# A change to a kernel

A Trainium2 kernel in raw Bass. Each change is traced through the code before it is run; then its result is given, and at the end why.

## The inputs

The reference program's inputs, by name, type and shape:

~~~text
L0_attn_hidden_states: float32 [1, 2048, 128]
L0_attn_Wq: float32 [128, 128]
L0_attn_Wk: float32 [128, 128]
L0_attn_Wv: float32 [128, 128]
L0_attn_Wg: float32 [128, 128]
L0_attn_Wo: float32 [128, 128]
L0_attn_lepe_w: float32 [128, 1, 5]
L0_attn_lepe_b: float32 [128]
L0_ffn_Wqkv: float32 [6, 128, 3072]
L0_ffn_q_scale: float32 [6, 64]
L0_ffn_k_scale: float32 [6, 64]
L0_ffn_Wo: float32 [6, 1024, 128]
L0_ffn_ln_g: float32 [6, 128]
L0_ffn_ln_b: float32 [6, 128]
L0_ffn_W1: float32 [6, 128, 682]
L0_ffn_b1: float32 [6, 682]
L0_ffn_W2: float32 [6, 341, 128]
L0_ffn_b2: float32 [6, 128]
~~~

## The kernel

This version passes the check below. Parts that the changes do not touch are left out, as marked.

~~~python
from contextlib import ExitStack
import concourse.bass as bass
import numpy as np
from concourse import mybir
F32 = mybir.dt.float32
F32R = mybir.dt.float32r
BF16 = mybir.dt.bfloat16
ALU = mybir.AluOpType
ACT = mybir.ActivationFunctionType
AX = mybir.AxisListType
P = 128
S = 2048
D = 128
T = 256
G = S // T
C = T // P
NCH = S // P
T1 = 512
G1 = S // T1
C1 = T1 // P
W = 32
NW = P // W
DEPTH = 6
N = DEPTH * G
H = 16
DH = 64
HALF = DH // 2
HQ = 4
HP = H // 2
INNER = H * DH
F = 341
FT = [(0, 128), (128, 128), (256, 85)]
KEYS = 2 * W
H1, DK = 8, 16
KLEPE = 5
NEG = -1e25
TINY = 1e-24
LN_EPS = 1e-5
QK_SCALE = 8.0
LG, LB, B1A, B1G, B2 = 0, 1, 2, 5, 8
VB, KB, QB = 0, 1, 2
HIGH = ("whv_done", "whk_done", "whq_done")
LOW = ("wlv_done", "wlk_done", "wlq_done")
PTB, WO, NORM, FF = 4, 5, 6, 7
SCHEDULE = """a_vs0 a_v0 a_vs1 b_lnq a_sqy0 a_sqx0 b_rcq a_v1 a_mx0 a_rot0 a_x0 a_my0 b_sub0 b_rq w_h1 b_scale0 a_sqy1
    b_max0 c_xs b_exp0 a_mx1 a_rot1 a_y0 c_xb b_nrm0 c_zsq a_sqx1 a_halo a_xs+1 a_my1 c_rs b_sum0 b_s0 b_scale1
    a_lnk b_rqt b_s1 a_sqy2 a_x1 b_pto0 b_sub1 c_zh a_rh a_y1 c_wo c_zl b_s2 c_mu b_s3 c_var a_norm0 a_x2 b_pto1
    a_rl a_rck a_y2 b_pt0 b_exp1 a_rot2 a_sqx2 b_max1 b_oto0 c_zn a_mx2 a_my2 b_sum1 c_gelu0 b_pt1 b_att0 b_nrm1
    b_att1 c_h0 w_l0 a_sp0 a_rot3 a_kn0 w_h0 a_xh+1 a_sp1 b_wo a_kn1 a_xl+1 a_x3 a_sqy3 b_pto2 a_y3 b_pt2 c_hm0
    c_h1 a_mx3 a_my3 w_l1 b_att2 c_hm1 c_gelu1 b_xb a_sqx3 b_pt3 c_h2 b_pto3 c_hm2 a_norm1 c_gelu2 b_att3 c_wh
    c_wl w_h2 c_fin c_down w_l2 b_oto1""".split()
LAG = {"w": 0, "a": 0, "b": 1, "c": 2}
EARLY = """a_xs0 a_xh0 a_xl0 a_halo0 a_v0 a_vs0 a_v1 a_vs1 a_x0 a_y0 a_mx0 a_my0 a_sqy0 a_sqx0 a_rot0
    a_x1 a_y1 a_mx1 a_my1 a_sqy1 a_sqx1 a_rot1 a_norm0 a_sum0 a_rck0 a_lnk0 a_rh0 a_rl0 a_sp0 a_sp1 a_kn0 a_kn1""".split()
def part(token):
    name, plus = (token[:-2], 1) if token.endswith("+1") else (token, 0)
    return name.rstrip("0123456789"), int(name[-1]) if name[-1].isdigit() else 0, LAG[token[0]] - plus
def run(parts, tail):
    for it in range(-1, N + 2):
        for name, i, lag in map(part, SCHEDULE):
            early = it == lag and name + str(i) in EARLY
            if name in parts and 0 <= it - lag < N and not early:
                parts[name](it - lag, i)
        if it >= N:
            for g in range(G - 2) if it == N else (G - 2, G - 1):
                tail(g)
def constants():
    f32 = np.float32
    t = np.arange(S, dtype=f32)
    half = np.arange(0, DH, 2, dtype=f32)
    inv_freq = (f32(1.0) / f32(10000.0) ** (half / f32(DH))).astype(f32)
    freqs = (t[:, None] * inv_freq[None, :]).astype(f32)
    base = ((half + f32(0.4 * DH)) / f32(1.4 * DH)).astype(f32)
    scale = (base[None, :] ** ((t - S // 2) / (W // 2)).astype(f32)[:, None]).astype(f32)
    cos, sin = np.cos(freqs), np.sin(freqs)
    per_token = [cos * scale, sin * scale, cos / scale, sin / scale]
    rope = np.stack([np.concatenate([a.T] * HQ, 0) for a in per_token], 1).astype(f32)
    rope = np.ascontiguousarray(rope.reshape(P, 4, G, T).transpose(2, 0, 1, 3))
    both = lambda a: np.concatenate([a, a], 1)
    inv1 = (f32(1.0) / f32(10000.0) ** (np.arange(0, DK, 2, dtype=f32) / f32(DK))).astype(f32)
    fr1 = (t[:, None] * inv1[None, :]).astype(f32)
    c1, s1 = both(np.cos(fr1)), both(np.sin(fr1))
    s1[:, :DK // 2] *= -1
    rope1 = np.stack([c1, s1], 1).astype(f32).reshape(NCH, P, 2, DK).transpose(1, 0, 2, 3)
    a = np.arange(P) % W
    kk = np.arange(KEYS)
    seen = (kk[None, :] >= a[:, None]) & (kk[None, :] <= a[:, None] + W)
    first = seen & ~((np.arange(P)[:, None] < W) & (kk[None, :] < W))
    mask = np.where(np.stack([first, seen, np.roll(first, W, 0)], 1), 0.0, NEG)
    ind = np.zeros((P, W), f32)
    sel = np.zeros((P, HQ, P), f32)
    for hq in range(HQ):
        ind[hq * W:(hq + 1) * W, hq] = 1
        for q in range(HQ):
            sel[W * q + hq, q, hq * W:(hq + 1) * W] = 1
# ... lines 96 to 105 left out
def program(nc, a):
    with ExitStack() as ctx:
        def sb(name, shape, dt=F32):
            return ctx.enter_context(nc.sbuf_tensor(name, shape, dt))
        def sem(name):
            return ctx.enter_context(nc.semaphore(name))
        ps = ctx.enter_context(nc.psum_tensor("ps", [P, 8, 512], F32))
        XA = sb("XA", [P, 1 + S])
        XB = sb("XB", [P, 1 + 2 * T])
# ... lines 115 to 122 left out
        vecc = sb("vecc", [P, 2, 9])
        Kt = sb("Kt", [P, 2, HQ, T])
        Kb = sb("Kb", [P, HP, T])
        Kh = sb("Kh", [P, HP, W])
        Qtb = sb("Qtb", [P, 2, 2, HQ, T])
        UV = sb("UV", [P, 2, 4, 2 * T])
        sq = sb("sq", [P, 2, 2, 2 * T])
        xs = sb("xs", [P, T])
        xh = sb("xh", [P, 2, T], F32R)
        xl = sb("xl", [P, 2, T], F32R)
        raw = sb("raw", [P, 3 * INNER])
        w1raw = sb("w1raw", [P, 2 * F])
        Vs = sb("Vs", [P, 2, C, 512])
        V2 = sb("V2", [P, 2, 4 * C, 512])
        E = sb("E", [P, C, HP, 2, KEYS])
        PT = sb("PT", [P, HP, P])
        OT = sb("OT", [P, C, HP, P])
        R = sb("R", [P, 2, T])
        Rh = sb("Rh", [P, T], F32R)
        Rl = sb("Rl", [P, T], F32R)
        rq = sb("rq", [P, C, HQ, HQ])
        mx = sb("mx", [P, C, H])
        rs = sb("rs", [P, C, H])
        ri = sb("ri", [P, C, H])
        zs = sb("zs", [P, T])
        zr = sb("zr", [P, T])
        zh = sb("zh", [P, T], F32R)
        zl = sb("zl", [P, T], F32R)
        hid = sb("hid", [P, 3, T])
        mask = sb("mask", [P, 3, KEYS], BF16)
        identb = sb("identb", [P, P], BF16)
        ident = sb("ident", [P, P])
        ind = sb("ind", [P, W])
        sel = sb("sel", [P, HQ, P], F32R)
        mean = sb("mean", [P, P])
        cen = sb("cen", [P, P])
        ln256 = sb("ln256", [P, 1])
        eps = sb("eps", [P, 1])
        zq = hid[:, 0, :]
        hf = D // 2
        V2flat = V2[:, :, :, :].rearrange("p a w n -> p (a w n)")
        xt = V2flat[:, 0:S].rearrange("p (c n) -> p c n", c=NCH)
        xn = V2flat[:, S:2 * S].rearrange("p (c n) -> p c n", c=NCH)
        wc = V2flat[:, 2 * S:2 * S + KLEPE * D].rearrange("p (i n) -> p i n", i=KLEPE)
        lrow = V2flat[:, 2 * S + KLEPE * D:2 * S + 2 * KLEPE * D].rearrange("p (i n) -> p i n", i=KLEPE)
        xr = raw[:, 0:S].rearrange("p (c n) -> p c n", c=NCH)
        Qt = Qtb[:, 0, :, :, :]
        Qb = Qtb[:, 1, :, :, :].rearrange("p h j t -> p (h j) t")
        Qflat = Qtb[:, :, :, :, :].rearrange("p a h j t -> p (a h j t)")
        qT = Qflat[:, 0:S]
        wb = Qflat[:, S:S + 5 * P]
        kvs = Qflat[:, S + 5 * P:S + 6 * P]
        ksb = Qflat[:, S + 6 * P:S + 7 * P]
        blk = Qflat[:, S + 7 * P:S + 8 * P]
        lw = Qflat[:, S + 8 * P:S + 8 * P + KLEPE + 1]
        ksum = Qflat[:, S + 8 * P + 8:S + 8 * P + 9]
        vsum = Qflat[:, S + 8 * P + 9:S + 8 * P + 10]
        xsum = Qflat[:, S + 8 * P + 10:S + 8 * P + 11]
        seq = Qflat[:, S + 8 * P + 11:S + 8 * P + 12]
        rope1 = rope[:, 1, :, :].rearrange("p i t -> p (i t)")[:, 0:NCH * 2 * DK].rearrange("p (c a n) -> p c a n", c=NCH, a=2)
        stats = E[:, 0, 0:4, :, :].rearrange("p j r n -> p (j r n)")[:, 0:6 * NCH].rearrange("p (c n) -> p c n", c=NCH)
        mv = E[:, 0, 4:8, :, :].rearrange("p j r n -> p (j r n)")[:, 0:2 * NCH].rearrange("p (c n) -> p c n", c=NCH)
        rstd1 = OT[:, 0, 0, 0:NCH]
        Eflat = E[:, :, :, :, :].rearrange("p c j r k -> p (c j r k)")
        den, mix = Eflat[:, 0:T1], Eflat[:, T1:2 * T1]
        o1 = [Eflat[:, (2 + i) * T1:(3 + i) * T1] for i in range(2)]
        sqf = sq[:, :, :, :].rearrange("p a b n -> p (a b) n")
        Kst = Kt[:, :, :, :].rearrange("p h q t -> p (h q) t")
        SEMS = """const_in x_in b1_in scratch_out out_done
            bn_done mv_done rs1_done xn_done xT_done qkv1_done u1_done qk1_done v1_done kv_done kvs_done
            qT_done xsum_done wc_done dn_done nm_done cp_done gt_done dv_done rd_done t1_done t2_done o1_done y1_done x1_done memset_done pool_set sel_done
            tab_in w_in w1_in veca_in wo_in w2_in vecc_in whv_done whk_done whq_done wlv_done wlk_done wlq_done w1h_done w1l_done xa_done xs_done xh_done xl_done
            vproj_done vs_done v2_in v2_halo k_in q_in proj_done sq_done mul_done rot_done norm_done rc_done ln_done r_done
            rh_done rl_done rkb_done khat_done k_halo rqt_done rq_done s_done e_done m_done sub_done p_done rs_done
            ri_done pt_done pts_done pn_done o_done ots_done wo_done xb_done cb_done z_act mu_done
            zsq_done var_done zln_done rstd_done zn_done zb_done zh_done zl_done h_done gelu_done hm_done w2_done
            fin_done fin_sum""".split()
        s = {name: sem(name) for name in SEMS}
        block = ctx.enter_context(nc.Block())
        @block.sync
        def _(e):
            e.dma_start(xt, a["x"].rearrange("(c p) n -> p c n", p=P)).then_inc(s["x_in"], 16)
            for dst, src in ((ident[:, :], a["c_ident"]), (Kst[:, 0:3, P:P + KEYS], a["c_mask"]),
                             (ind[:, :], a["c_ind"]), (Kst[:, 0:HQ, 0:P], a["c_sel"])):
                e.dma_start(dst, src).then_inc(s["const_in"], 16)
            for i, name in enumerate(("Wq", "Wk", "Wv", "Wg", "Wo")):
                e.dma_start(wb[:, i * P:(i + 1) * P], a[name]).then_inc(s["b1_in"], 16)
            e.dma_start(blk, a["c_blk"]).then_inc(s["b1_in"], 16)
            e.dma_start(lw, a["lepe"]).then_inc(s["b1_in"], 16)
            e.dma_start(lrow, a["lrow"]).then_inc(s["b1_in"], 16)
            e.dma_start(rope1, a["c_rope1"]).then_inc(s["b1_in"], 16)
            def weights_a(l):
                if l:
                    for low in LOW:
                        e.wait_ge(s[low], l)
                    e.wait_ge(s["mul_done"], (l - 1) * G * 16)
                e.dma_start(raw[:, :], a["Wqkv"][l]).then_inc(s["w_in"], 16)
                e.dma_start(veca[:, l % 2, :], a["veca"][l]).then_inc(s["veca_in"], 16)
            def weights_b(l):
                if l:
                    e.wait_ge(s["wo_done"], l * G * C)
                e.dma_start(wo[:, :, :], a["Wo2"][l]).then_inc(s["wo_in"], 16)
            def weights_c(l):
                if l:
                    e.wait_ge(s["w1l_done"], l)
                    e.wait_ge(s["xa_done"], l * G)
                e.dma_start(w1raw[:, :], a["W1"][l]).then_inc(s["w1_in"], 16)
                e.dma_start(vecc[:, l % 2, :], a["vecc"][l]).then_inc(s["vecc_in"], 16)
            def weights_d(l):
                if l:
                    e.wait_ge(s["w2_done"], l * G)
                e.dma_start(w2[:, :, :], a["W2"][l]).then_inc(s["w2_in"], 16)
            def tables(m):
                if m:
                    e.wait_ge(s["tab_in"], m * 16)
                if m == 1:
                    e.wait_ge(s["u1_done"], 3 * NCH)
                if m >= 2:
                    e.wait_ge(s["mul_done"], (m - 1) * 16)
                e.dma_start(rope[:, m % 2, :, :], a["c_rope"][m % G]).then_inc(s["tab_in"], 16)
            def windows(m):
                e.wait_ge(s["vs_done"], m * 4 + 4)
                if m:
                    e.wait_ge(s["v2_halo"], m * 32)
                if m >= 2:
                    e.wait_ge(s["o_done"], (m - 1) * C)
                for r in range(2):
                    for w in range(NW):
                        e.dma_start(V2[r * DH + W:(r + 1) * DH, m % 2, C * w:C * w + C, :],
                                    Vs[w * W:(w + 1) * W, r, :, :]).then_inc(s["v2_in"], 16)
                    for w in range(NW - 1):
                        e.dma_start(V2[r * DH:r * DH + W, m % 2, C * w + C:C * w + 2 * C, :],
                                    Vs[w * W:(w + 1) * W, r, :, :]).then_inc(s["v2_in"], 16)
                    e.dma_start(V2[r * DH:r * DH + W, m % 2, 1, :], Vs[P - W:P, r, 0, :]).then_inc(s["v2_in"], 16)
            def halo(m):
                e.wait_ge(s["v2_in"], (m + 1) * 256)
                if m:
                    e.wait_ge(s["o_done"], (m - 1) * C + 1)
                for r in range(2):
                    e.dma_start(V2[r * DH:r * DH + W, 1 - m % 2, 0, :],
                                V2[r * DH + W:(r + 1) * DH, m % 2, 4 * C - 1, :]).then_inc(s["v2_halo"], 16)
            def keys(m):
                e.wait_ge(s["khat_done"], m * 2 + 2)
                e.wait_ge(s["k_halo"], m + 1)
                if m:
                    e.wait_ge(s["s_done"], m * C)
                for hq in range(HQ):
                    for half in range(2):
                        p0, j0 = hq // 2 * DH + half * W, hq % 2 * HQ
                        e.dma_start(Kb[p0:p0 + W, j0:j0 + HQ, :],
                                    Kt[hq * W:(hq + 1) * W, half, :, :]).then_inc(s["k_in"], 16)
            def queries(m):
                e.wait_ge(s["rot_done"], m * 8 + 8)
                if m:
                    e.wait_ge(s["s_done"], m * C)
                for hq in range(HQ):
                    for half in range(2):
                        p0, j0 = hq // 2 * DH + half * W, hq % 2 * HQ
                        e.dma_start(Qb[p0:p0 + W, j0:j0 + HQ, :],
                                    Qt[hq * W:(hq + 1) * W, half, :, :]).then_inc(s["q_in"], 16)
            weights_a(0)
            weights_b(0)
            weights_c(0)
            weights_d(0)
            tables(0)
            tables(1)
            keys(0)
            e.wait_ge(s["x1_done"], G1)
            e.dma_start(a["scratch"].rearrange("(c p) n -> p c n", p=P), xt).then_inc(s["scratch_out"], 16)
            e.wait_ge(s["scratch_out"], 16)
            for m in range(N):
                l, g = m // G, m % G
                if 0 < m < N - 1:
                    tables(m + 1)
                if g == 1 and l:
                    weights_b(l)
                if g == 2 and l:
                    weights_d(l)
                windows(m)
                if m:
                    keys(m)
                queries(m)
                halo(m)
                if g == 0 and l + 1 < DEPTH:
                    weights_a(l + 1)
                if g == 2 and l + 1 < DEPTH:
                    weights_c(l + 1)
            for low in LOW:
                e.wait_ge(s[low], DEPTH)
            e.dma_start(xr, a["scratch"].rearrange("(c p) n -> p c n", p=P)).then_inc(s["scratch_out"], 16)
            out = a["out"].rearrange("(c p) n -> p c n", p=P)
            for g in range(G):
                e.wait_ge(s["fin_sum"], g + 1)
                e.dma_start(out[:, g * C:(g + 1) * C, :], xr[:, g * C:(g + 1) * C, :]).then_inc(s["out_done"], 16)
            e.wait_ge(s["out_done"], 16 * G)
        @block.tensor
        def _(e):
            def mm(out, lhsT, rhs, start=True, stop=True, **kw):
                return e.matmul(out, lhsT, rhs, start=start, stop=stop, **kw)
            def mm3(out, hi, lo, mh, ml, start=True, stop=True):
                mm(out, hi, mh, start, False)
                mm(out, lo, mh, False, False)
                return mm(out, hi, ml, False, stop)
            e.wait_ge(s["const_in"], 64)
            e.wait_ge(s["memset_done"], 5)
            for g in range(G1):
                for c in range(C1):
                    e.wait_ge(s["xn_done"], g * C1 + c + 1)
                    ins = e.transpose(ps[:, g, c * P:(c + 1) * P], xn[:, g * C1 + c, :], ident[:, :])
                ins.then_inc(s["xT_done"], 1)
            e.wait_ge(s["b1_in"], 16 * 9)
            def kv_sums(c):
                e.wait_ge(s["qk1_done"], c + 1)
                e.wait_ge(s["v1_done"], c + 1)
                b = c % 2
                k_t = UV[:, b, 1, P:2 * P]
                mm(ps[:, 2, 0:P + 1], k_t, sqf[:, b, 0:P + 1], c == 0, c == NCH - 1)
                if c >= 4 and c % 2 == 0:
                    e.wait_ge(s["qT_done"], c // 2 - 1)
                e.transpose(ps[:, 4 + (c // 2) % 2, (c % 2) * P:(c % 2 + 1) * P], UV[:, b, 1, 0:P],
                            ident[:, :]).then_inc(s["kv_done"], 1)
            e.wait_ge(s["xa_done"], G)
            for c in range(NCH):
                if c >= 2:
                    e.wait_ge(s["u1_done"], 3 * (c - 1))
# ... lines 348 to 350 left out
                if c >= 1:
                    kv_sums(c - 1)
            kv_sums(NCH - 1)
            e.wait_ge(s["xsum_done"], 1)
            mm(ps[:, 2, P + 1:P + 2], wb[:, 2 * P:3 * P], xsum).then_inc(s["kv_done"], 1)
            e.wait_ge(s["u1_done"], 3 * NCH)
            e.wait_ge(s["v1_done"], NCH)
            def a_v(m, c):
                xs = slice(c * P, (c + 1) * P)
                if c == 0:
                    e.wait_ge(s["xl_done"], m + 1)
                if c == 0 and m % G == 0:
                    e.wait_ge(s["wlv_done"], m // G + 1)
                for r in range(2):
                    if c == 1:
                        e.wait_ge(s["vs_done"], m * 4 + r + 1)
                    elif m and r == 0:
                        e.wait_ge(s["sq_done"], m * 8)
                    elif m:
                        e.wait_ge(s["mul_done"], m * 16)
                    cols = slice(VB * INNER + r * 512, VB * INNER + (r + 1) * 512)
                    mm3(ps[:, r, :], xh[:, m % 2, xs], xl[:, m % 2, xs], wh[:, cols], wl[:, cols]).then_inc(s["vproj_done"], 1)
            def project(m, p, half):
                for i in range(2):
                    c0 = (KB if p < 2 else QB) * INNER + half * 512 + (2 * (p % 2) + i) * P
                    ins = mm3(ps[:, half, i * T:(i + 1) * T], wh[:, c0:c0 + P], wl[:, c0:c0 + P], xh[:, m % 2, :],
                              xl[:, m % 2, :])
                ins.then_inc(s["proj_done"], 1)
            def a_x(m, p):
                if p % 2 == 0 and m % G == 0:
                    e.wait_ge(s[LOW[KB + p // 2]], m // G + 1)
                if p == 0:
                    e.wait_ge(s["vs_done"], m * 4 + 3)
                elif p == (3 if m else 2):
                    e.wait_ge(s["khat_done"], m * 2 + 1)
                else:
                    e.wait_ge(s["sq_done"], m * 8 + 2 * p)
                project(m, p, 0)
            def a_y(m, p):
                if p == 0:
                    e.wait_ge(s["vs_done"], m * 4 + 4)
                elif p == (3 if m else 2):
                    e.wait_ge(s["khat_done"], m * 2 + 2)
                else:
                    e.wait_ge(s["mul_done"], m * 16 + 4 * p)
                project(m, p, 1)
# ... lines 397 to 408 left out
            def a_sp(m, b):
                e.wait_ge(s["rl_done"], m + 1)
                if b == 0:
                    e.wait_ge(s["sq_done"], m * 8 + (6 if m else 4))
                else:
                    e.wait_ge(s["mul_done"], m * 16 + (12 if m else 8))
                for i in range(2):
                    out = ps[:, b, i * T:(i + 1) * T]
                    mm(out, sel[:, 2 * b + i, :], Rh[:, :], True, False)
                    ins = mm(out, sel[:, 2 * b + i, :], Rl[:, :], False, True)
                ins.then_inc(s["rkb_done"], 1)
            def b_rqt(n, _):
                e.wait_ge(s["r_done"], n * 2 + 2)
                for c in range(C):
                    ins = e.transpose(ps[:, NORM, T + c * P:T + (c + 1) * P], R[:, 1, c * P:(c + 1) * P], ident[:, :])
                ins.then_inc(s["rqt_done"], 1)
            def b_s(n, i):
                c, heads = i // 2, range(i % 2 * HQ, i % 2 * HQ + HQ)
                if n == 0 and i == 0:
                    e.wait_ge(s["x1_done"], G1)
                chosen = 0 if n % G == 0 and c == 0 else 1
                if i % 2 == 0:
# ... lines 431 to 497 left out
            def b_wo(n, _):
                out_proj(n, 0)
            def c_wo(j, _):
                out_proj(j, 1)
            def c_mu(j, _):
                e.wait_ge(s["z_act"], j * 2 + 2)
                mm(ps[:, WO, 0:T], cen[:, :], zs[:, :]).then_inc(s["mu_done"], 1)
            def c_var(j, _):
                e.wait_ge(s["zsq_done"], j + 1)
                mm(ps[:, WO, T:2 * T], mean[:, :], zq[:, :]).then_inc(s["var_done"], 1)
# ... lines 508 to 520 left out
            def c_down(j, _):
                e.wait_ge(s["hm_done"], j * 3 + 3)
                if j % G == 0:
                    e.wait_ge(s["w2_in"], j // G * 16 + 16)
                for i, (_, width) in enumerate(FT):
                    ins = mm(ps[:, FF, 0:T], w2[0:width, i, :], hid[0:width, i, :], i == 0, i == 2)
                ins.then_inc(s["w2_done"], 1)
# ... lines 528 to 530 left out
                    e.wait_ge(s["fin_sum"], g - 1)
                else:
                    e.wait_ge(s["sq_done"], N * 8)
                    e.wait_ge(s["mul_done"], N * 16)
                for c in range(C):
                    ins = e.transpose(ps[:, g % 2, c * P:(c + 1) * P], XA[:, 1 + g * T + c * P:1 + g * T + (c + 1) * P],
                                      ident[:, :])
                ins.then_inc(s["fin_done"], 1)
            def tokens_of(g):
                return slice(1 + g * T1, 1 + (g + 1) * T1)
            def m_sums(g):
                e.wait_ge(s["kvs_done"], 4)
                e.wait_ge(s["qT_done"], NCH // 2)
                if g:
                    e.wait_ge(s["dv_done"], g)
                mm(ps[:, 2, :], ksb, qT[:, g * T1:(g + 1) * T1]).then_inc(s["dn_done"], 1)
                if g:
                    e.wait_ge(s["t1_done"], g)
                mm(ps[:, 5, :], kvs, qT[:, g * T1:(g + 1) * T1]).then_inc(s["nm_done"], 1)
            def m_conv(g):
                e.wait_ge(s["wc_done"], 1)
                if g:
                    e.wait_ge(s["t2_done"], g)
                for k, i in enumerate((2, 0, 1, 3, 4)):
                    lo, hi = max(0, 2 - i - g * T1), min(T1, S + 2 - i - g * T1)
                    x0 = 1 + g * T1 + i - 2
                    ins = mm(ps[:, 3, lo:hi], wc[:, i, :], XA[:, x0 + lo:x0 + hi], k == 0, k == KLEPE - 1,
                             skip_group_check=True)
                ins.then_inc(s["cp_done"], 1)
            def m_gate(g):
                if g:
                    e.wait_ge(s["o1_done"], g)
                mm(ps[:, 4, :], wb[:, 3 * P:4 * P], XA[:, tokens_of(g)]).then_inc(s["gt_done"], 1)
            def m_out(g):
                e.wait_ge(s["o1_done"], g + 1)
                if g:
                    e.wait_ge(s["x1_done"], g)
                for c in range(C1):
                    ins = mm(ps[:, 7, c * P:(c + 1) * P], o1[g % 2][:, c * P:(c + 1) * P], wb[:, 4 * P:5 * P])
                ins.then_inc(s["y1_done"], 1)
            a_v(0, 0)
            m_conv(0)
            m_sums(0)
            a_v(0, 1)
            m_gate(0)
            m_sums(1)
            a_x(0, 0)
            a_y(0, 0)
            m_out(0)
            m_conv(1)
            m_gate(1)
            m_sums(2)
            a_x(0, 1)
            a_y(0, 1)
            m_out(1)
            m_conv(2)
            m_gate(2)
            m_sums(3)
            a_norm(0, 0)
            m_out(2)
            m_conv(3)
            e.wait_ge(s["sel_done"], 4)
            a_sp(0, 0)
            a_sp(0, 1)
            m_gate(3)
            m_out(3)
            run({"a_v": a_v, "a_x": a_x, "a_y": a_y, "a_norm": a_norm, "a_sp": a_sp, "b_rqt": b_rqt, "b_s": b_s, "b_pt": b_pt,
                 "b_att": b_att, "b_wo": b_wo, "c_wo": c_wo, "c_mu": c_mu, "c_var": c_var, "c_h": c_h,
                 "c_down": c_down}, tail)
        @block.vector
        def _(e):
            e.memset(mean[:, :], 1.0 / D).then_inc(s["memset_done"], 1)
            e.memset(XA[:, 0:1], 0.0).then_inc(s["memset_done"], 1)
            e.memset(XB[:, 0:1], 0.0).then_inc(s["memset_done"], 1)
            e.memset(sqf[:, 0:2, P:P + 1], 1.0).then_inc(s["memset_done"], 1)
            e.memset(seq, float(S)).then_inc(s["memset_done"], 1)
            e.wait_ge(s["x_in"], 16)
            for c in range(NCH):
                e.bn_stats(stats[:, c, :], xt[:, c, :]).then_inc(s["bn_done"], 1)
            for c in range(NCH):
                e.wait_ge(s["bn_done"], c + 1)
                e.bn_aggr(mv[:, c, :], stats[:, c, :]).then_inc(s["mv_done"], 1)
            e.wait_ge(s["mv_done"], NCH)
            e.tensor_scalar(rstd1, mv[:, :, 1], LN_EPS, None, ALU.add).then_inc(s["mv_done"], 1)
            e.wait_ge(s["rs1_done"], 2)
            for c in range(NCH):
                e.tensor_scalar(xn[:, c, :], xt[:, c, :], mv[:, c, 0:1], rstd1[:, c:c + 1], ALU.subtract,
                                ALU.mult).then_inc(s["xn_done"], 1)
            e.wait_ge(s["const_in"], 64)
            e.tensor_copy(sel[:, :, :], Kst[:, 0:HQ, 0:P]).then_inc(s["sel_done"], 1)
            e.tensor_copy(mask[:, :, :], Kst[:, 0:3, P:P + KEYS]).then_inc(s["sel_done"], 1)
            e.tensor_copy(identb[:, :], ident[:, :]).then_inc(s["sel_done"], 1)
            e.tensor_scalar(cen[:, :], ident[:, :], -1.0 / D, None, ALU.add).then_inc(s["sel_done"], 1)
            for g in range(G1):
                e.wait_ge(s["xT_done"], g + 1)
                e.tensor_copy(XA[:, 1 + g * T1:1 + (g + 1) * T1], ps[:, g, :]).then_inc(s["xa_done"], 2)
            e.wait_ge(s["b1_in"], 16 * 9)
            hd = DK // 2
            for c in range(NCH):
                e.wait_ge(s["qkv1_done"], c + 1)
                if c >= 2:
                    e.wait_ge(s["qk1_done"], c - 1)
                src = ps[:, c % 2, 0:2 * P].rearrange("p (h d) -> p h d", d=DK)
                u = UV[:, c % 2, 0, 0:2 * P].rearrange("p (h d) -> p h d", d=DK)
                v = UV[:, c % 2, 0, 2 * P:4 * P].rearrange("p (h d) -> p h d", d=DK)
                tab = lambda i, d0, d1: rope1[:, c, i:i + 1, d0:d1].broadcast_to([P, 2 * H1, d1 - d0])
                e.tensor_tensor(u, src, tab(0, 0, DK), ALU.mult).then_inc(s["u1_done"], 1)
# ... lines 638 to 642 left out
                e.tensor_tensor(UV[:, c % 2, 1, 0:2 * P], UV[:, c % 2, 0, 0:2 * P], UV[:, c % 2, 0, 2 * P:4 * P],
                                ALU.add).then_inc(s["qk1_done"], 1)
            e.wait_ge(s["kv_done"], NCH + 1)
            e.tensor_scalar(ksum, ps[:, 2, P:P + 1], float(DK) ** -0.5, None, ALU.mult).then_inc(s["kvs_done"], 1)
            e.tensor_copy(vsum, ps[:, 2, P + 1:P + 2]).then_inc(s["kvs_done"], 1)
# ... lines 648 to 650 left out
            def m_ratio(g):
                e.wait_ge(s["dv_done"], g + 1)
                e.reciprocal(den, den).then_inc(s["rd_done"], 1)
                e.wait_ge(s["nm_done"], g + 1)
                e.wait_ge(s["rd_done"], g + 1)
                e.scalar_tensor_tensor(mix, ps[:, 5, :], vsum, den, ALU.add, ALU.mult).then_inc(s["t1_done"], 1)
            def m_mix(g):
                e.wait_ge(s["cp_done"], g + 1)
                e.wait_ge(s["t1_done"], g + 1)
                e.scalar_tensor_tensor(mix, ps[:, 3, :], lw[:, KLEPE:KLEPE + 1], mix, ALU.add, ALU.add).then_inc(s["t2_done"], 1)
                e.wait_ge(s["gt_done"], g + 1)
                e.wait_ge(s["t2_done"], g + 1)
                if g >= 2:
                    e.wait_ge(s["y1_done"], g - 1)
                e.tensor_tensor(o1[g % 2], ps[:, 4, :], mix, ALU.mult).then_inc(s["o1_done"], 1)
            def m_add(g):
                e.wait_ge(s["y1_done"], g + 1)
                xg = xt[:, g * C1:(g + 1) * C1, :]
                e.tensor_tensor(xg, ps[:, 7, :].rearrange("p (c n) -> p c n", c=C1), xg, ALU.add).then_inc(s["x1_done"], 1)
            def multiply(m, p, half):
                side, l = p // 2, m // G
                for i in range(2):
                    slot, table = ((0, 0), (1, 1), (2, 1), (3, 0))[2 * half + i]
                    t0 = (2 if side == 0 else 0) + table
                    e.scalar_tensor_tensor(UV[:, p % 2, slot, :].rearrange("p (i t) -> p i t", i=2),
# ... lines 676 to 678 left out
                                           ALU.mult).then_inc(s["mul_done"], 1)
            def a_mx(m, p):
                if p == 0:
                    e.wait_ge(s["tab_in"], m * 16 + 16)
                if p == 0 and m % G == 0:
                    e.wait_ge(s["veca_in"], m // G * 16 + 16)
                if m or p >= 2:
                    e.wait_ge(s["rot_done"], m * 8 + 2 * p - 2)
                e.wait_ge(s["proj_done"], m * 8 + 2 * p + 1)
                multiply(m, p, 0)
            def a_my(m, p):
                e.wait_ge(s["sq_done"], m * 8 + 2 * p + 1)
                multiply(m, p, 1)
            def clamp(step, side):
                e.wait_ge(s["norm_done"], step * 2 + side + 1)
                if step and side == 0:
                    e.wait_ge(s["rl_done"], step)
                elif step:
                    e.wait_ge(s["rqt_done"], step)
                e.tensor_scalar(R[:, side, :], ps[:, NORM, side * T:(side + 1) * T], TINY, None,
                                ALU.max).then_inc(s["rc_done"], 1)
            def a_rck(m, _):
                clamp(m, 0)
            def b_rcq(n, _):
                clamp(n, 1)
            def a_kn(m, b):
                e.wait_ge(s["rkb_done"], m * 2 + b + 1)
                e.wait_ge(s["rot_done"], m * 8 + 2 * b + 2)
                k = Kt[:, :, 2 * b:2 * b + 2, :]
                r = ps[:, b:b + 1, :].rearrange("p o (i t) -> p o i t", i=2)
                e.tensor_tensor(k, r.broadcast_to([P, 2, 2, T]), k, ALU.mult).then_inc(s["khat_done"], 1)
            def b_rq(n, _):
                e.wait_ge(s["rqt_done"], n + 1)
                rqt = ps[:, NORM, T:T + C * P].rearrange("p (c q r) -> p c r q", c=C, q=HQ)
                e.tensor_scalar(rq[:, :, :, :], rqt[:, :, 0:HQ, :], QK_SCALE, None, ALU.mult).then_inc(s["rq_done"], 1)
            def heads(x):
                return x.rearrange("p j r k -> p (j r) k")
# ... lines 716 to 724 left out
            def b_max(n, c):
                e.wait_ge(s["e_done"], n * C + c + 1)
                e.tensor_reduce(mx[:, c], heads(E[:, c]), AX.X, ALU.max).then_inc(s["m_done"], 1)
            def b_sum(n, c):
                e.wait_ge(s["p_done"], n * C + c + 1)
                e.tensor_reduce(rs[:, c], heads(E[:, c]), AX.X, ALU.add).then_inc(s["rs_done"], 1)
                e.wait_ge(s["rs_done"], n * C + c + 1)
                e.reciprocal(ri[:, c], rs[:, c]).then_inc(s["ri_done"], 1)
# ... lines 733 to 742 left out
            def b_xb(n, _):
                residual(n, 0)
            def c_xb(j, _):
                residual(j, 1)
            def c_zn(j, _):
                e.wait_ge(s["rstd_done"], j + 1)
                if j % G == 0:
                    e.wait_ge(s["vecc_in"], j // G * 16 + 16)
                e.scalar_tensor_tensor(zs[:, :], ps[:, WO, 0:T], vecc[:, j // G % 2, LG:LG + 1], zr[:, :], ALU.mult,
                                       ALU.mult).then_inc(s["zn_done"], 1)
            def c_hm(j, i):
                width = FT[i][1]
                e.wait_ge(s["gelu_done"], j * 3 + i + 1)
                e.scalar_tensor_tensor(hid[0:width, i, :], ps[0:width, FF, T:2 * T],
                                       vecc[0:width, j // G % 2, B1A + i:B1A + i + 1], hid[0:width, i, :], ALU.add,
                                       ALU.mult).then_inc(s["hm_done"], 1)
            def c_fin(j, _):
                e.wait_ge(s["w2_done"], j + 1)
                e.wait_ge(s["xs_done"], min(j + 2, N) * 2)
                x0 = 1 + j % 2 * T
                e.scalar_tensor_tensor(XA[:, j % G * T + 1:j % G * T + T + 1], ps[:, FF, 0:T],
                                       vecc[:, j // G % 2, B2:B2 + 1], XB[:, x0:x0 + T], ALU.add,
                                       ALU.add).then_inc(s["xa_done"], 1)
            def tail(g):
                e.wait_ge(s["scratch_out"], 32)
                e.wait_ge(s["fin_done"], g + 1)
                xg = xr[:, g * C:(g + 1) * C, :]
                e.tensor_tensor(xg, ps[:, g % 2, 0:T].rearrange("p (c n) -> p c n", c=C), xg, ALU.add).then_inc(s["fin_sum"], 1)
            m_ratio(0)
            m_mix(0)
            m_ratio(1)
            a_mx(0, 0)
            a_my(0, 0)
            m_add(0)
            m_mix(1)
            m_ratio(2)
            a_mx(0, 1)
            a_my(0, 1)
            m_add(1)
            m_mix(2)
            m_ratio(3)
            a_rck(0, 0)
            m_add(2)
            a_kn(0, 0)
            a_kn(0, 1)
            m_mix(3)
            m_add(3)
            run({"a_mx": a_mx, "a_my": a_my, "a_rck": a_rck, "b_rcq": b_rcq, "a_kn": a_kn, "b_rq": b_rq, "b_scale": b_scale,
                 "b_max": b_max, "b_sum": b_sum, "b_xb": b_xb, "c_xb": c_xb, "c_zn": c_zn,
                 "c_hm": c_hm, "c_fin": c_fin}, tail)
        @block.scalar
        def _(e):
            def act(out, in_, f=ACT.Copy, **kw):
                return e.activation(out, in_, f, **kw)
            def logarithm_and_exponential():
                e.preload_act_table_set("natural_log_exp_and_others")
            logarithm_and_exponential()
            e.wait_ge(s["mv_done"], NCH + 1)
            act(rstd1, rstd1, ACT.Ln).then_inc(s["rs1_done"], 1)
            e.wait_ge(s["rs1_done"], 1)
            act(rstd1, rstd1, ACT.Exp, scale=-0.5).then_inc(s["rs1_done"], 1)
            e.wait_ge(s["memset_done"], 5)
            e.wait_ge(s["pool_set"], 2)
            def high_parts(i):
                o = slice(i * INNER, (i + 1) * INNER)
                act(wh[:, o], raw[:, o]).then_inc(s[HIGH[i]], 1)
            e.wait_ge(s["w_in"], 16)
            for i in range(3):
                high_parts(i)
            e.wait_ge(s["xa_done"], G)
            act(Eflat[:, 0:S], XA[:, 1:1 + S], accum_out=xsum).then_inc(s["xsum_done"], 1)
            def q_transposed(pr):
                e.wait_ge(s["kv_done"], 2 * pr + 2)
                act(qT[:, pr * 2 * P:(pr + 1) * 2 * P], ps[:, 4 + pr % 2, 0:2 * P]).then_inc(s["qT_done"], 1)
            for c in range(NCH):
                e.wait_ge(s["qkv1_done"], c + 1)
                if c >= 2:
                    e.wait_ge(s["kv_done"], c - 1)
                act(sqf[:, c % 2, 0:P], ps[:, 6 + c % 2, 0:P]).then_inc(s["v1_done"], 1)
                if c >= 3 and c % 2 == 1:
                    q_transposed(c // 2 - 1)
            q_transposed(NCH // 2 - 1)
            e.wait_ge(s["w1_in"], 16)
            act(w1h[:, :], w1raw[:, :]).then_inc(s["w1h_done"], 1)
            def w_h(k, i):
                l = k // G + 1
                if k % G == G - 1 and l < DEPTH:
                    e.wait_ge(s["w_in"], l * 16 + 16)
# ... lines 831 to 835 left out
            def c_wh(j, _):
                l = j // G + 1
                if j % G == G - 1 and l < DEPTH:
                    e.wait_ge(s["w1_in"], l * 16 + 16)
                    e.wait_ge(s["h_done"], j * 3 + 3)
                    act(w1h[:, :], w1raw[:, :]).then_inc(s["w1h_done"], 1)
            def a_xs(m, _):
                x0 = m % G * T
                e.wait_ge(s["xa_done"], m + 1)
                if m:
                    e.wait_ge(s["xl_done"], m)
                act(xs[0:hf, :], XA[0:hf, x0 + 1:x0 + 1 + T]).then_inc(s["xs_done"], 1)
                act(xs[hf:, :], XA[hf:, x0:x0 + T]).then_inc(s["xs_done"], 1)
            def a_xh(m, _):
                e.wait_ge(s["xs_done"], m * 2 + 2)
                if m >= 2:
                    e.wait_ge(s["proj_done"], (m - 1) * 8)
                act(xh[:, m % 2, :], xs[:, :]).then_inc(s["xh_done"], 1)
            def a_halo(m, _):
                if m % G:
                    e.wait_ge(s["k_in"], m * 128)
                    e.wait_ge(s["s_done"], (m - 1) * C + 1)
                    act(Kh[:, :, :], Kb[:, :, T - W:]).then_inc(s["k_halo"], 1)
            def a_vs(m, c):
                if c == 0 and m:
                    e.wait_ge(s["v2_in"], m * 256)
                for r in range(2):
                    e.wait_ge(s["vproj_done"], m * 4 + 2 * c + r + 1)
                    act(Vs[:, r, c, :], ps[:, r, :]).then_inc(s["vs_done"], 1)
            def a_sqy(m, p):
                e.wait_ge(s["proj_done"], m * 8 + 2 * p + 2)
                if m or p >= 2:
                    e.wait_ge(s["norm_done"], m * 2 + p // 2)
                act(sq[:, p % 2, 1, :], ps[:, 1, :], ACT.Square).then_inc(s["sq_done"], 1)
            def a_sqx(m, p):
                e.wait_ge(s["mul_done"], m * 16 + 4 * p + 2)
                act(sq[:, p % 2, 0, :], ps[:, 0, :], ACT.Square).then_inc(s["sq_done"], 1)
            def inverse_root(step, side):
                e.wait_ge(s["rc_done"], step * 2 + side + 1)
                act(R[:, side, :], R[:, side, :], ACT.Ln, scale=2.0 ** 16).then_inc(s["ln_done"], 1)
                e.wait_ge(s["ln_done"], step * 2 + side + 1)
                act(R[:, side, :], R[:, side, :], ACT.Exp, scale=-0.5, bias=ln256[:, 0:1]).then_inc(s["r_done"], 1)
            def a_lnk(m, _):
                inverse_root(m, 0)
            def b_lnq(n, _):
                inverse_root(n, 1)
            def a_rh(m, _):
                e.wait_ge(s["r_done"], m * 2 + 1)
                if m:
                    e.wait_ge(s["rkb_done"], m * 2)
                act(Rh[:, :], R[:, 0, :]).then_inc(s["rh_done"], 1)
            def b_exp(n, c):
                e.wait_ge(s["sub_done"], n * C + c + 1)
                act(E[:, c], E[:, c], ACT.Exp).then_inc(s["p_done"], 1)
            def b_pto(n, i):
                e.wait_ge(s["pt_done"], n * 4 + i + 1)
                if i % 2 == 0 and (i or n):
                    e.wait_ge(s["o_done"], n * C + i // 2)
                act(PT[:, i % 2 * HQ:i % 2 * HQ + HQ, :], ps[:, PTB, :]).then_inc(s["pts_done"], 1)
            def b_oto(n, c):
                for i in range(2):
                    if i == 0:
                        e.wait_ge(s["o_done"], n * C + c + 1)
                    if i == 0 and n:
                        e.wait_ge(s["wo_done"], (n - 1) * C + c + 1)
                    act(OT[:, c, 4 * i:4 * i + 4, :], ps[:, 2 + i, :]).then_inc(s["ots_done"], 1)
# ... lines 902 to 907 left out
                act(zs[0:hf, :], XB[0:hf, x0 + 1:x0 + 1 + T]).then_inc(s["z_act"], 1)
                act(zs[hf:, :], XB[hf:, x0:x0 + T]).then_inc(s["z_act"], 1)
            def c_zsq(j, _):
                e.wait_ge(s["mu_done"], j + 1)
                act(zq[:, :], ps[:, WO, 0:T], ACT.Square).then_inc(s["zsq_done"], 1)
            def c_rs(j, _):
                e.wait_ge(s["var_done"], j + 1)
                act(zr[:, :], ps[:, WO, T:2 * T], ACT.Ln, bias=eps[:, 0:1]).then_inc(s["zln_done"], 1)
                e.wait_ge(s["zln_done"], j + 1)
                act(zr[:, :], zr[:, :], ACT.Exp, scale=-0.5).then_inc(s["rstd_done"], 1)
            def c_zh(j, _):
                e.wait_ge(s["zn_done"], j + 1)
                act(zs[:, :], zs[:, :], ACT.Identity, bias=vecc[:, j // G % 2, LB:LB + 1]).then_inc(s["zb_done"], 1)
                e.wait_ge(s["zb_done"], j + 1)
                act(zh[:, :], zs[:, :]).then_inc(s["zh_done"], 1)
            def c_gelu(j, i):
                width = FT[i][1]
                e.wait_ge(s["h_done"], j * 3 + i + 1)
                act(hid[0:width, i, :], ps[0:width, FF, 0:T], ACT.Gelu,
                    bias=vecc[0:width, j // G % 2, B1G + i:B1G + i + 1]).then_inc(s["gelu_done"], 1)
                if i == 2:
                    logarithm_and_exponential()
            def m_den(g):
                e.wait_ge(s["dn_done"], g + 1)
                if g:
                    e.wait_ge(s["t1_done"], g)
                act(den, ps[:, 2, :], ACT.Identity, bias=seq).then_inc(s["dv_done"], 1)
            a_xs(0, 0)
            a_xh(0, 0)
            a_vs(0, 0)
            m_den(0)
            a_vs(0, 1)
            m_den(1)
            a_sqy(0, 0)
            a_sqx(0, 0)
            m_den(2)
            a_sqy(0, 1)
            a_sqx(0, 1)
            m_den(3)
            a_lnk(0, 0)
            a_rh(0, 0)
            run({"w_h": w_h, "c_wh": c_wh, "a_xs": a_xs, "a_xh": a_xh, "a_halo": a_halo, "a_vs": a_vs, "a_sqy": a_sqy, "a_sqx": a_sqx,
                 "a_lnk": a_lnk, "b_lnq": b_lnq, "a_rh": a_rh, "b_exp": b_exp, "b_pto": b_pto, "b_oto": b_oto, "c_xs": c_xs,
                 "c_zsq": c_zsq, "c_rs": c_rs, "c_zh": c_zh, "c_gelu": c_gelu}, lambda g: None)
        @block.gpsimd
        def _(e):
            e.memset(ln256[:, :], float(np.log(256.0))).then_inc(s["pool_set"], 1)
            e.memset(eps[:, :], LN_EPS).then_inc(s["pool_set"], 1)
            def low_parts(i):
                o = slice(i * INNER, (i + 1) * INNER)
                e.tensor_tensor(wl[:, o], raw[:, o], wh[:, o], ALU.subtract).then_inc(s[LOW[i]], 1)
            for i in range(3):
                e.wait_ge(s[HIGH[i]], 1)
                low_parts(i)
            e.wait_ge(s["b1_in"], 16 * 9)
            e.tensor_tensor(wc, lrow, wb[:, 2 * P:3 * P].unsqueeze(1).broadcast_to([P, KLEPE, D]), ALU.mult).then_inc(s["wc_done"], 1)
            e.wait_ge(s["w1h_done"], 1)
            e.tensor_tensor(w1l[:, :], w1raw[:, :], w1h[:, :], ALU.subtract).then_inc(s["w1l_done"], 1)
            def w_l(k, i):
                l = k // G + 1
                if k % G == G - 1 and l < DEPTH:
                    e.wait_ge(s[HIGH[i]], l + 1)
                    low_parts(i)
            def c_wl(j, _):
                l = j // G + 1
                if j % G == G - 1 and l < DEPTH:
                    e.wait_ge(s["w1h_done"], l + 1)
                    e.tensor_tensor(w1l[:, :], w1raw[:, :], w1h[:, :], ALU.subtract).then_inc(s["w1l_done"], 1)
            def a_xl(m, _):
                e.wait_ge(s["xh_done"], m + 1)
                e.tensor_tensor(xl[:, m % 2, :], xs[:, :], xh[:, m % 2, :], ALU.subtract).then_inc(s["xl_done"], 1)
            def a_halo(m, _):
                if m % G == 0:
                    if m:
                        e.wait_ge(s["s_done"], (m - 1) * C + 1)
                    e.memset(Kh[:, :, :], 0.0).then_inc(s["k_halo"], 1)
            def a_rot(m, p):
                if p == 0:
                    e.wait_ge(s["sel_done"], 4)
                if m == 0 and p == 2:
                    e.wait_ge(s["x1_done"], G1)
                if m and p % 2 == 0:
                    e.wait_ge(s["k_in" if p == 0 else "q_in"], m * 128)
                q = 2 * (p % 2)
                for half, (x, y, op, count) in enumerate(((0, 2, ALU.subtract, 3), (3, 1, ALU.add, 4))):
                    e.wait_ge(s["mul_done"], m * 16 + 4 * p + count)
                    dst = (Kt if p < 2 else Qt)[:, half, q:q + 2, :]
                    u, v = (UV[:, p % 2, i, :].rearrange("p (i t) -> p i t", i=2) for i in (x, y))
                    e.tensor_tensor(dst, u, v, op).then_inc(s["rot_done"], 1)
            def a_rl(m, _):
                e.wait_ge(s["rh_done"], m + 1)
                e.tensor_tensor(Rl[:, :], R[:, 0, :], Rh[:, :], ALU.subtract).then_inc(s["rl_done"], 1)
            def b_sub(n, c):
                e.wait_ge(s["m_done"], n * C + c + 1)
                ev = E[:, c].rearrange("p j r k -> p (j r) k")
                e.tensor_tensor(ev, ev, mx[:, c].unsqueeze(2).broadcast_to([P, H, KEYS]), ALU.subtract).then_inc(s["sub_done"], 1)
            def c_zl(j, _):
                e.wait_ge(s["zh_done"], j + 1)
                e.tensor_tensor(zl[:, :], zs[:, :], zh[:, :], ALU.subtract).then_inc(s["zl_done"], 1)
            def b_nrm(n, c):
                e.wait_ge(s["ri_done"], n * C + c + 1)
                ev = E[:, c].rearrange("p j r k -> p (j r) k")
                e.tensor_tensor(ev, ev, ri[:, c].unsqueeze(2).broadcast_to([P, H, KEYS]), ALU.mult).then_inc(s["pn_done"], 1)
            a_xl(0, 0)
            a_halo(0, 0)
            a_rot(0, 0)
            a_rot(0, 1)
            a_rl(0, 0)
            run({"b_nrm": b_nrm, "w_l": w_l, "c_wl": c_wl, "c_zl": c_zl, "a_xl": a_xl, "a_halo": a_halo, "a_rot": a_rot, "a_rl": a_rl, "b_sub": b_sub},
                lambda g: None)
def kernel(**inputs):
    import numpy as _np
    import concourse.bacc as _bacc
    from concourse import mybir as _mybir
    from concourse.bass_utils import run_bass_kernel_spmd as _run
    inp = {k: _np.ascontiguousarray(v) for k, v in inputs.items()}
    A = lambda k: inp["L0_attn_" + k]
    B = lambda k: inp["L0_ffn_" + k]
    arrays = {"x": A("hidden_states").reshape(S, D)}
    for k in ("Wq", "Wk", "Wv", "Wg", "Wo"):
        arrays[k] = A(k).T
    arrays["lrow"] = _np.broadcast_to(A("lepe_w").reshape(D, KLEPE).T.reshape(1, KLEPE, D), (P, KLEPE, D))
    arrays["lepe"] = _np.concatenate([A("lepe_w").reshape(D, KLEPE), A("lepe_b").reshape(D, 1)], 1)
    wqkv = B("Wqkv").reshape(DEPTH, D, 3, INNER)
    by_half = lambda x: x.reshape(DEPTH, D, HQ, HQ, 2, HALF).transpose(0, 1, 4, 2, 3, 5).reshape(DEPTH, D, INNER)
    by_pair = lambda x: x.reshape(DEPTH, D, HQ, 2, 2, DH).transpose(0, 1, 3, 4, 2, 5).reshape(DEPTH, D, INNER)
    arrays["Wqkv"] = _np.concatenate([by_pair(wqkv[:, :, 2]), by_half(wqkv[:, :, 1]), by_half(wqkv[:, :, 0])], 2)
    arrays["W1"] = B("W1")
    arrays["Wo2"] = B("Wo").reshape(DEPTH, 2, 2, 2, 2, DH, D).transpose(0, 2, 5, 3, 4, 1, 6).reshape(DEPTH, P, HP, D)
    w2 = _np.zeros((DEPTH, 3 * P, D), _np.float32)
    w2[:, :F] = B("W2")
    arrays["W2"] = w2.reshape(DEPTH, 3, P, D).transpose(0, 2, 1, 3)
    halves = lambda x: _np.tile(x.reshape(DEPTH, 1, 2, HALF), (1, HQ, 1, 1)).transpose(0, 1, 3, 2).reshape(DEPTH, P, 2)
    arrays["veca"] = _np.concatenate([halves(B("k_scale")), halves(B("q_scale"))], 2)
    vecc = _np.zeros((DEPTH, P, 9), _np.float32)
    vecc[:, :, LG], vecc[:, :, LB], vecc[:, :, B2] = B("ln_g"), B("ln_b"), B("b2")
    for i, (f0, m) in enumerate(FT):
        vecc[:, :m, B1A + i] = B("b1")[:, f0:f0 + m]
        vecc[:, :m, B1G + i] = B("b1")[:, F + f0:F + f0 + m]
    arrays["vecc"] = vecc
    arrays.update(constants())
    arrays = {k: _np.ascontiguousarray(v) for k, v in arrays.items()}
    nc = _bacc.Bacc("TRN2", target_bir_lowering=False, num_devices=1)
    aps = {k: nc.dram_tensor("in_" + k, v.shape, _mybir.dt.from_np(v.dtype), kind="ExternalInput").ap()
           for k, v in arrays.items()}
    aps["out"] = nc.dram_tensor("out_0", (S, D), _mybir.dt.float32, kind="ExternalOutput").ap()
    aps["scratch"] = nc.dram_tensor("scratch", (S, D), _mybir.dt.float32, kind="Internal").ap()
    program(nc, aps)
    r = _run(nc, [{"in_" + k: v for k, v in arrays.items()}], core_ids=[0])
    return r.results[0]["out_0"].reshape(1, S, D)
~~~

## The check

Each version is built for the chip and then run in the instruction-level simulator with its race detector on. The run must end, and the outputs must be finite and agree with the reference within bounds. A version can fail by a data race, a semaphore race, a deadlock, NaN or inf, wrong values, a read of memory that it has not written, or a refusal by the build. The simulator fills memory that was never written with NaN and refuses most reads of bytes that still belong to an earlier tile.

## Change 1, to the kernel above

~~~diff
--- before.py
+++ after.py
@@ -51,7 +51,8 @@
     c_wl w_h2 c_fin c_down w_l2 b_oto1""".split()
 LAG = {"w": 0, "a": 0, "b": 1, "c": 2}
 EARLY = """a_xs0 a_xh0 a_xl0 a_halo0 a_v0 a_vs0 a_v1 a_vs1 a_x0 a_y0 a_mx0 a_my0 a_sqy0 a_sqx0 a_rot0
-    a_x1 a_y1 a_mx1 a_my1 a_sqy1 a_sqx1 a_rot1 a_norm0 a_sum0 a_rck0 a_lnk0 a_rh0 a_rl0 a_sp0 a_sp1 a_kn0 a_kn1""".split()
+    a_x1 a_y1 a_mx1 a_my1 a_sqy1 a_sqx1 a_rot1 a_norm0 a_sum0 a_rck0 a_lnk0 a_rh0 a_rl0 a_sp0 a_sp1 a_kn0 a_kn1
+    a_x2 a_y2 a_mx2 a_my2 a_sqy2 a_sqx2 a_rot2""".split()
 def part(token):
     name, plus = (token[:-2], 1) if token.endswith("+1") else (token, 0)
     return name.rstrip("0123456789"), int(name[-1]) if name[-1].isdigit() else 0, LAG[token[0]] - plus
@@ -161,10 +162,11 @@
         zq = hid[:, 0, :]
         hf = D // 2
         V2flat = V2[:, :, :, :].rearrange("p a w n -> p (a w n)")
-        xt = V2flat[:, 0:S].rearrange("p (c n) -> p c n", c=NCH)
+        xt = V2flat[:, 3 * S:4 * S].rearrange("p (c n) -> p c n", c=NCH)
         xn = V2flat[:, S:2 * S].rearrange("p (c n) -> p c n", c=NCH)
-        wc = V2flat[:, 2 * S:2 * S + KLEPE * D].rearrange("p (i n) -> p i n", i=KLEPE)
-        lrow = V2flat[:, 2 * S + KLEPE * D:2 * S + 2 * KLEPE * D].rearrange("p (i n) -> p i n", i=KLEPE)
+        w0 = 2 * S + 512
+        wc = V2flat[:, w0:w0 + KLEPE * D].rearrange("p (i n) -> p i n", i=KLEPE)
+        lrow = V2flat[:, w0 + KLEPE * D:w0 + 2 * KLEPE * D].rearrange("p (i n) -> p i n", i=KLEPE)
         xr = raw[:, 0:S].rearrange("p (c n) -> p c n", c=NCH)
         Qt = Qtb[:, 0, :, :, :]
         Qb = Qtb[:, 1, :, :, :].rearrange("p h j t -> p (h j) t")
@@ -286,10 +288,10 @@
             weights_d(0)
             tables(0)
             tables(1)
+            windows(0)
             keys(0)
             e.wait_ge(s["x1_done"], G1)
             e.dma_start(a["scratch"].rearrange("(c p) n -> p c n", p=P), xt).then_inc(s["scratch_out"], 16)
-            e.wait_ge(s["scratch_out"], 16)
             for m in range(N):
                 l, g = m // G, m % G
                 if 0 < m < N - 1:
@@ -298,8 +300,10 @@
                     weights_b(l)
                 if g == 2 and l:
                     weights_d(l)
-                windows(m)
+                if m == 1:
+                    e.wait_ge(s["scratch_out"], 16)
                 if m:
+                    windows(m)
                     keys(m)
                 queries(m)
                 halo(m)
@@ -569,8 +573,8 @@
                     ins = mm(ps[:, 7, c * P:(c + 1) * P], o1[g % 2][:, c * P:(c + 1) * P], wb[:, 4 * P:5 * P])
                 ins.then_inc(s["y1_done"], 1)
             a_v(0, 0)
+            m_sums(0)
             m_conv(0)
-            m_sums(0)
             a_v(0, 1)
             m_gate(0)
             m_sums(1)
@@ -593,6 +597,8 @@
             a_sp(0, 0)
             a_sp(0, 1)
             m_gate(3)
+            a_x(0, 2)
+            a_y(0, 2)
             m_out(3)
             run({"a_v": a_v, "a_x": a_x, "a_y": a_y, "a_norm": a_norm, "a_sp": a_sp, "b_rqt": b_rqt, "b_s": b_s, "b_pt": b_pt,
                  "b_att": b_att, "b_wo": b_wo, "c_wo": c_wo, "c_mu": c_mu, "c_var": c_var, "c_h": c_h,
@@ -786,6 +792,8 @@
             a_kn(0, 0)
             a_kn(0, 1)
             m_mix(3)
+            a_mx(0, 2)
+            a_my(0, 2)
             m_add(3)
             run({"a_mx": a_mx, "a_my": a_my, "a_rck": a_rck, "b_rcq": b_rcq, "a_kn": a_kn, "b_rq": b_rq, "b_scale": b_scale,
                  "b_max": b_max, "b_sum": b_sum, "b_xb": b_xb, "c_xb": c_xb, "c_zn": c_zn,
@@ -946,6 +954,8 @@
             m_den(3)
             a_lnk(0, 0)
             a_rh(0, 0)
+            a_sqy(0, 2)
+            a_sqx(0, 2)
             run({"w_h": w_h, "c_wh": c_wh, "a_xs": a_xs, "a_xh": a_xh, "a_halo": a_halo, "a_vs": a_vs, "a_sqy": a_sqy, "a_sqx": a_sqx,
                  "a_lnk": a_lnk, "b_lnq": b_lnq, "a_rh": a_rh, "b_exp": b_exp, "b_pto": b_pto, "b_oto": b_oto, "c_xs": c_xs,
                  "c_zsq": c_zsq, "c_rs": c_rs, "c_zh": c_zh, "c_gelu": c_gelu}, lambda g: None)
@@ -985,7 +995,7 @@
                 if p == 0:
                     e.wait_ge(s["sel_done"], 4)
                 if m == 0 and p == 2:
-                    e.wait_ge(s["x1_done"], G1)
+                    e.wait_ge(s["nm_done"], G1)
                 if m and p % 2 == 0:
                     e.wait_ge(s["k_in" if p == 0 else "q_in"], m * 128)
                 q = 2 * (p % 2)
@@ -1013,6 +1023,7 @@
             a_rot(0, 0)
             a_rot(0, 1)
             a_rl(0, 0)
+            a_rot(0, 2)
             run({"b_nrm": b_nrm, "w_l": w_l, "c_wl": c_wl, "c_zl": c_zl, "a_xl": a_xl, "a_halo": a_halo, "a_rot": a_rot, "a_rl": a_rl, "b_sub": b_sub},
                 lambda g: None)
 def kernel(**inputs):
~~~

### Trace

1. The hunks in order.
- `EARLY` gains `a_x2 a_y2 a_mx2 a_my2 a_sqy2 a_sqx2 a_rot2`, so `run` skips them for step 0.
- Views of `V2flat` change: `xt` goes from 0:S to 3S:4S, and `wc`/`lrow` start at `w0 = 2 * S + 512`.
- Sync: `windows(0)` comes before `keys(0)`. The wait on `scratch_out` moves to `m == 1`, and `windows(m)` goes under `if m`.
- PE: `m_sums(0)` precedes `m_conv(0)` (banks 2, 5, 3), and `a_x(0, 2)`, `a_y(0, 2)` (banks 0, 1) precede `m_out(3)`.
- Vector: `a_mx(0, 2)`, `a_my(0, 2)` (UV slot 0) precede `m_add(3)`.
- Scalar: `a_sqy(0, 2)`, `a_sqx(0, 2)` follow `a_rh(0, 0)`.
- Pool: the wait for p == 2 becomes `nm_done` >= 4 instead of `x1_done`, and `a_rot(0, 2)` joins the prologue.

2. Layout of V2. The shape is [P, 2, 8, 512], 8192 elements per partition, so slot 0 is 0:4096 and slot 1 is 4096:8192. The new views are xn 2048:4096, wc 4608:5248, lrow 5248:5888 and xt 6144:8192. None overlap and all lie in bounds. Elements 0:2048 now have no view.

3. Does early `windows(0)` overwrite live data? It writes slot 0 only, so `xn` is the candidate. It waits `vs_done` >= 4, which follows `vproj_done` 4. PE had already passed `e.wait_ge(s["xa_done"], G)`, i.e. 8, and Vector gives 2 per copy after `xT_done` 1 to 4. All transposes of `xn` are therefore complete. Closed by that `xa_done` wait.

4. Does `halo(0)` collide with anything while the scratch DMA is in flight? It writes slot 1, index 0, which is 4096:4608. wc begins at 4608 and xt at 6144, so nothing overlaps. `windows(1)` does overwrite xt and wc, after `scratch_out` >= 16. That DMA was issued after `x1_done` 4, which follows y1, o1, t2 and `cp_done` 4. Closed.

5. Sync progress. `windows(0)` needs Scalar's `a_vs(0, 1)`, which needs PE `a_v(0, 1)`. PE first runs `m_sums(0)`, needing `kvs_done` 4 and `qT_done` 8, then `m_conv(0)`, needing `wc_done`. None of those depend on a later Sync DMA: `tables(1)` is already issued. v2_in receives 2 * (4 + 3 + 1) * 16 = 256, and `halo(0)` asks for 256. The count holds.

6. PE additions. `a_x(0, 2)` waits `wlq_done` 1 and `khat_done` 1; `a_y(0, 2)` waits `khat_done` 2. Vector issues both `a_kn` before `m_mix(3)`, whose inputs `cp_done` 4 and `gt_done` 4 come before `a_x(0, 2)` on PE. No cycle. Banks 0 and 1 were last read by those two `a_kn`. `proj_done` reaches 5 and 6.

7. Vector and Scalar additions. `a_mx(0, 2)` waits `rot_done` 2 and `proj_done` 5, giving `mul_done` 9 and 10. `a_sqy(0, 2)` waits `proj_done` 6 and `norm_done` 1 (the body of a_norm is partly left out; `a_norm(0, 0)` is issued earlier) and gives `sq_done` 5. `a_my(0, 2)` waits exactly 5 and gives 11 and 12. `a_sqx(0, 2)` waits 10 and gives `sq_done` 6. Next, `a_x(0, 3)` waits `sq_done` 6 and `a_y(0, 3)` waits `mul_done` 12. The chain advances and the thresholds match.

8. Is `nm_done` >= 4 enough for `a_rot(0, 2)`? It writes `Qt[:, half, 0:2, :]`, inside Qflat 0:2048, i.e. `qT`. The readers of qT are the two matmuls of each `m_sums(g)`; the `nm_done` one is last. The Trainium skill (TensorE: Matmul & The Clock Gate) states that matmuls complete in program order, so 4 covers all eight. wb, blk and lw start at S and are not touched; `queries(0)`, which writes there, still comes after Sync's `x1_done` wait. Closed.

9. Which bytes of slot 0 did the old `xt` supply beyond its own use? For r in 0, 1 and slot 0, `windows(0)` writes:
- upper halves (partitions r*64+32 to r*64+63): indices 2w, 2w+1 for w = 0..3, so 0 to 7;
- lower halves (r*64 to r*64+31): indices 2w+2, 2w+3 for w = 0..2, so 2 to 7;
- lower halves, index 1, from `Vs[P - W:P, r, 0, :]`.

The lower half of index 0 is left out: partitions 0..31 and 64..95, elements 0:512. For m > 0 it comes from `halo(m - 1)`, but no halo runs before step 0. `halo(0)` targets slot `1 - m % 2` = 1. `halo(1)` first fills slot 0's index 0, and it waits `o_done` >= 1, after the first attention chunk.

10. Does anything else write those bytes? The five memsets counted by `memset_done` touch mean, XA, XB, sqf and seq. Pool's memsets are ln256, eps and Kh. The key halo is zeroed, the value halo is not. Before the change, `xt` at 0:2048 covered all 128 partitions of index 0 with the finite input x. Now `xt` is elsewhere, `xn` starts at 2048, and no printed line writes 0:512 there. In the simulator those bytes are NaN.

11. Does attention step 0, chunk 0 read them? The body of b_att is left out, so the exact operand is not visible. The surrounding structure is: `E` has KEYS = 64 per head, `PT` holds 128 partitions for two groups of 64 keys, and V2 pairs 32 previous tokens with 32 current ones at `r * DH`. `chosen = 0 if n % G == 0 and c == 0` picks the mask `first`, which sets NEG for kk < W in the first window. That makes the halo probabilities zero rather than removing the rows. A matmul over 64 partitions with zero weights gives 0 * NaN = NaN. Only a special 32-partition contraction at the start would avoid this; no printed line suggests one, and mask `first` together with the Kh memset points the other way.

12. Do later first windows behave the same? At n = 8, slot 0's index 0 lower half was filled by `halo(7)` from real data, so only n = 0 is exposed. A NaN there would enter OT at chunk 0, then `out_proj` and XB, and reach later layers through XA.

13. Weighing. Ordering, counts, Qt/qT aliasing and the scratch DMA all close. What remains is the lower half of V2 slot 0, index 0, initialised before only by `xt` and now written by nobody before the first attention. Bytes are present in the allocation and belong to no other tile, so the expected symptom is NaN from the fill and not a refused access. The forecast is NaN on the way to the output, with the unseen b_att as the remaining doubt.

Verdict before the run: it produces NaN or inf (chance of passing: 17 in 100).

### Result

The version read memory that it had not written, or went out of bounds.

~~~text
RuntimeError: Attempt to read data for sbuf tensor V2 (id: 29) accessed memory that's partially uninitialized
~~~

## Trying a fix

Steps 9 to 11 found it: `V2` slot 0, index 0, partitions 0 to 31 and 64 to 95, has no writer before attention 0. The message names `V2`, but neither range nor reader; `b_att` is the likely reader. A finite fill ordered before both `windows(0)` and attention is needed.

~~~diff
--- before.py
+++ after.py
@@ -329,5 +329,5 @@
                 return mm(out, hi, ml, False, stop)
             e.wait_ge(s["const_in"], 64)
-            e.wait_ge(s["memset_done"], 5)
+            e.wait_ge(s["memset_done"], 6)
             for g in range(G1):
                 for c in range(C1):
@@ -611,4 +611,5 @@
             e.memset(sqf[:, 0:2, P:P + 1], 1.0).then_inc(s["memset_done"], 1)
             e.memset(seq, float(S)).then_inc(s["memset_done"], 1)
+            e.memset(V2[:, 0, 0, :], 0.0).then_inc(s["memset_done"], 1)
             e.wait_ge(s["x_in"], 16)
             for c in range(NCH):
@@ -810,5 +811,5 @@
             e.wait_ge(s["rs1_done"], 1)
             act(rstd1, rstd1, ACT.Exp, scale=-0.5).then_inc(s["rs1_done"], 1)
-            e.wait_ge(s["memset_done"], 5)
+            e.wait_ge(s["memset_done"], 6)
             e.wait_ge(s["pool_set"], 2)
             def high_parts(i):
~~~

The zero fill covers elements 0:512, which no prologue view now uses. PE waits for all six memsets before any attention. Scalar does too before `vs_done`, so the DMAs of `windows(0)` overwrite the upper halves only afterwards. The lower halves stay zero until `halo(1)`. No space is added. The new risks are a left-out wait on the old count of 5 and a second fault in the reordered prologue, hidden by the first; both look small. Chance of passing: 88 in 100.

The patched version passed the check.

The pass confirms that the unwritten bytes were the fault and that no second one lay behind it in the simulator; the patched version was not run on a chip. It is a cure: the sixth memset is counted by PE and by Scalar. All hunks of the change stay. The fill covers all 128 partitions, though only 0 to 31 and 64 to 95 lack another writer before the first attention. "`b_att` is the likely reader" rests on a left-out body.

## Why change 1 failed

The deciding rule, from the message, is that most reads covering never-written bytes, like this one of `V2`, are refused, whatever weight the values get later. Before the change `xt = V2flat[:, 0:S]` had put finite x there on all partitions, as a leftover of the setup.

The `first` mask should make the weights of those rows exactly zero, so any finite filler drops out. On a chip the bytes would hold whatever was left there: harmless if finite, NaN if not, so harm is unclear (not run).

The trace in hindsight. The trace reached the cause but not the symptom. Steps 9 and 10 decided it, by listing the indices that `windows(0)` writes and finding no other writer.

Step 13 is false where it says "the expected symptom is NaN from the fill and not a refused access". The run stopped on the read of V2 itself, before any NaN was reported.

Step 11 rested on the left-out `b_att`, and neither the message nor the pass names the instruction. The other hunks stand unaltered in the patched version, and its pass supports steps 3 to 8, though it tests none of them alone.

To carry over. When a setup view is moved off a buffer it shares with the main loop, list which bytes of the old place the loop reads before it writes them, masked rows included, since the old view may have been their only initialiser.
